# A change to a kernel

A Trainium2 kernel in Tile. Each change is traced through the code before it is run; then its result is given, and at the end why.

## The inputs

From the reference program:

~~~python
kernel_name = 'mk_conv_attn_hybrid_d2_conv_nchw256_c1d509'
~~~

The reference program's inputs, by name, type and shape:

~~~text
x: float32 [8, 256, 32, 32]
L0_conv_wq: float32 [4, 64, 64]
L0_conv_wk: float32 [4, 64, 64]
L0_conv_wv: float32 [4, 64, 64]
L0_conv_w_off_dw: float32 [64, 1, 6, 6]
L0_conv_b_off_dw: float32 [64]
L0_conv_w_off_pw: float32 [2, 64]
L0_conv_cpb_w1: float32 [64, 2]
L0_conv_cpb_b1: float32 [64]
L0_conv_cpb_w2: float32 [64, 64]
L0_conv_cpb_b2: float32 [64]
L0_conv_cpb_w3: float32 [1, 64]
L0_conv_cpb_b3: float32 [1]
L0_conv_w_out: float32 [256, 256]
L0_conv_b_out: float32 [256]
L1_attn_q_weight: float32 [256, 256]
L1_ffn_router_w: float32 [8, 256]
L1_ffn_w1: float32 [8, 256, 256]
L1_ffn_b1: float32 [8, 256]
L1_ffn_w2: float32 [8, 256, 256]
L1_ffn_b2: float32 [8, 256]
~~~

## The kernel

This version passes the check below. Parts that the changes do not touch are left out, as marked.

~~~python
from contextlib import ExitStack
import numpy as np
import concourse.bass as bass
import concourse.tile as tile
from concourse import mybir
from concourse._compat import with_exitstack
F32 = mybir.dt.float32
I32 = mybir.dt.int32
AF = mybir.ActivationFunctionType
ALU = mybir.AluOpType
AX = mybir.AxisListType
PSUM = bass.MemoryType.PSUM
P = 128
C = 256
H = W = 32
N = H * W
NJ = 64
KS = 6
E = 8
Q = 256
EPS = 1e-5
SLOTS = 256
TILES = (2 * N + E * (SLOTS - 1)) // SLOTS
_PAR = [
    ("wq", 256), ("wk", 256), ("wv", 256), ("wo", 512), ("w2", 128), ("z3", 47),
    ("dw", 36), ("dwb", 1), ("pw", 4), ("w1x", 1), ("w1y", 1), ("cb1", 1), ("cb2", 1), ("cb3", 1),
    ("bo", 2), ("rw", 64),
# ... lines 28 to 35 stand in the diff
    for name, n in spec:
        out[name] = slice(at, at + n)
        at += n
    return out, at
PAR, NPAR = _columns(_PAR)
CST, NCST = _columns(_CST)
STEPS = 128
# ... lines 43 to 48 stand in the diff
        tc.add_manual_dep(
            ins, before.name,
            mybir.DependencyInfo(mybir.DependencyClass.NoSync, mybir.DependencyReason.DATA),
            reason="in order",
        )
    for ins in tc.nc.cur_bb.bb.instructions:
        before, others = last.get(ins.engine), loose.setdefault(ins.engine, [])
        if before is not None and (ins.name in free or not others):
            after(ins, before)
        if ins.name in free:
            others.append(ins)
        else:
            for other in others:
                after(ins, other)
# ... lines 63 to 76 stand in the diff
    abpool = ctx.enter_context(tc.tile_pool(name="ab", bufs=2))
    dram = ctx.enter_context(tc.tile_pool(name="dram", bufs=3, space=bass.MemoryType.DRAM))
    ps_s = ctx.enter_context(tc.tile_pool(name="ps_s", bufs=1, space=PSUM))
    ps_h = ctx.enter_context(tc.tile_pool(name="ps_h", bufs=2, space=PSUM))
    ps_a = ctx.enter_context(tc.tile_pool(name="ps_a", bufs=1, space=PSUM))
# ... lines 82 to 89 stand in the diff
        return ps_m.tile([P, 512], F32, tag="ps", name=name)
    def tokens(name):
        return big(name).rearrange("p a (m d) -> p (a m) d", d=C)
    def acc(name):
        return ps_a.tile([P, 512], F32, tag="acc", name=name)
    attending = False
    def aside(name):
        return psum(name) if attending else acc(name)
    def xin(b):
        return x[b].rearrange("(k p) h w -> p k (h w)", p=P)
    xb0 = big("xb")
    nc.sync.dma_start(out=xb0, in_=xin(0))
    cs = cpool.tile([P, NCST], F32, name="cs")
    nc.scalar.dma_start(out=cs, in_=cst)
    pr_ = cpool.tile([P, NPAR], F32, name="pr_")
# ... lines 105 to 118 stand in the diff
    wo = par_("wo").rearrange("p (k o) -> p k o", k=2)
    rw = par_("rw").rearrange("p (k e) -> p k e", k=2)
    base = cst_("base")
    rev = cst_("rev")
    pw = par_("pw")
    pwf = cpool.tile([P, 4, 32], F32, name="pwf")
    nc.vector.tensor_copy(pwf, pw.unsqueeze(2).to_broadcast([P, 4, 32]))
    frames = [cpool.tile([P, 2, H + 2, W + 2], F32, name=f"qp{n}") for n in range(2)]
    for qp in frames:
        nc.gpsimd.memset(qp, 0.0)
    kvd = cpool.tile([P, 2, P], F32, name="kvd")
# ... lines 130 to 136 stand in the diff
    nc.vector.tensor_copy(lin_[:, 0:1], lp[:, 0:1])
    nc.vector.tensor_copy(lin_[:, 1:2], par_("cb2"))
    lp = psum("lin")
# ... lines 140 to 150 stand in the diff
        return slice(q * Q, (q + 1) * Q)
    def run(steps):
        for _ in steps:
            pass
    xss = [nc.dram_tensor(f"xs{n}", [TILES * SLOTS, C], F32, kind="Internal").ap() for n in range(2)]
    power = cpool.tile([P, 8], F32, name="power")
    nc.vector.memset(power, -0.5)
# ... lines 158 to 166 stand in the diff
        for k in range(2):
            for h in range(2):
                nc.vector.bn_stats(stats[:, k, h, :], xb[:, k, halves(h)])
            nc.vector.bn_aggr(mv[:, k, :], stats[:, k, :, :].rearrange("p h s -> p (h s)"))
            yield 0
        gm = aside("gm")
        nc.tensor.matmul(gm[:, 0:2], lhsT=cst_("gavg"), rhs=mv[:, :, 0], start=True, stop=True)
        gmean = small.tile([P, 2], F32, name="gmean")
# ... lines 175 to 237 left out
        nc.vector.tensor_scalar(ft, gk[:, 512:640], -1.0, cst_("gq"), ALU.mult, ALU.add)
        fl = one.tile([P, 2 * NJ], F32, name="fl")
        nc.scalar.activation(fl, ft, AF.Abs)
        nc.scalar.activation(fl, fl, AF.Ln, bias=1.0)
# ... lines 242 to 256 left out
        st["fd"] = fd
        c3 = small.tile([P, 2, 2, 16], F32, name="c3")
        fdv = fd.rearrange("k (m q) (x h g y) -> q g m k h x y", q=4, x=2, h=2, g=2)
        for q in range(4):
            for g in range(2):
                r0 = 32 * q + 16 * g
                for k in range(2):
                    nc.sync.dma_start(out=c3[r0 : r0 + 16, k], in_=fdv[q, g, :, k, :, 1, :])
# ... lines 265 to 274 stand in the diff
        nc.scalar.activation(hx, hx, AF.Relu, bias=1.0, scale=-1.0)
        yield 0
        wt = big("wt")
        wt = wt.rearrange("p a (t f) -> p (a t) f", f=256)
        cy = cst_("cy")
        for t in range(0, 10, 2):
            if t:
                w2_ = wt[:, t - 2 : t, :]
                nc.gpsimd.tensor_tensor(w2_, w2_, hx.unsqueeze(1).to_broadcast([P, 2, 256]), ALU.mult)
            if t < 8:
                for u in (t, t + 1):
                    nc.scalar.activation(wt[:, u, :], gk[:, 256:512], AF.Abs, bias=cy[:, u : u + 1])
                w2_ = wt[:, t : t + 2, :]
                nc.scalar.activation(w2_, w2_, AF.Relu, bias=1.0, scale=-1.0)
                yield 0
        xt = big("xt")
        xt = xt.rearrange("p a (t k c) -> p (a t) k c", k=2, c=P)
        for u in range(4):
            tp = aside("tp")
            tpv = tp.rearrange("p (t k c) -> p t k c", k=2, c=P)
            for t in range(2):
# ... lines 296 to 302 stand in the diff
            for t in range(8):
                nc.tensor.matmul(
                    kv[:, k * P : (k + 1) * P], lhsT=xt[:, t, k, :], rhs=wt[:, t, k * P : (k + 1) * P],
                    start=(t == 0), stop=(t == 7),
                )
        for g in range(2):
            d = slice(g * 64, (g + 1) * 64)
# ... lines 310 to 321 left out
        kd = small.tile([P, 2, P], F32, name="kd")
        nc.vector.tensor_scalar(kd, kp[:, 0:256].rearrange("p (k j) -> p k j", k=2), 0.125, None, ALU.mult)
        vt = small.tile([P, 2, P], F32, name="vt")
        nc.vector.tensor_copy(vt, kp[:, 256:512].rearrange("p (k j) -> p k j", k=2))
# ... lines 326 to 331 stand in the diff
        nc_ = abpool.tile([P, 2, 8, 16], F32, name="nc")
        taf = ta.rearrange("p s g x -> p s (g x)")
        nbf = nb.rearrange("p s g y -> p s (g y)")
        ss = slice(part * 16, (part + 1) * 16)
        for r in range(2):
            rs = slice(64 * r, 64 * r + 64)
            nc.sync.dma_start(out=taf[rs], in_=fd[k, r, ss, 0:64].partition_broadcast(64))
            nc.sync.dma_start(out=nbf[rs], in_=fd[k, r, ss, 64 + 32 * h : 96 + 32 * h].partition_broadcast(64))
        def scale():
            nc.scalar.activation(taf, taf, AF.Identity, bias=par_("cb1"), scale=par_("w1x"))
            nc.vector.tensor_scalar(nbf, nbf, par_("w1y"), -1.0, ALU.mult, ALU.mult)
        def second():
            cps = [psum("cp") for _ in range(2)]
# ... lines 345 to 366 stand in the diff
    def second_layer(h1, nc_):
        h2p = ps_h.tile([P, 2, 512], F32, tag="h2p", name="h2p")
        for r, g in ((0, 0), (1, 1), (0, 1), (1, 0)):
            rs, gs = slice(64 * r, 64 * r + 64), slice(64 * g, 64 * g + 64)
            nc.tensor.matmul(
                h2p[gs, r, :], lhsT=par_("w2")[rs, gs], rhs=h1[rs, g].rearrange("p y x -> p (y x)"),
                start=True, stop=True, tile_position=(64 * r, 64 * g),
            )
        h2 = hpool.tile([P, 2, 512], F32, name="h2", bufs=8)
# ... lines 376 to 383 left out
    def third_layer(st, k, h, part, h2s):
        if part == 0:
            st["sim"] = ps_s.tile([P, 512], F32, tag="sim", name="sim")
# ... lines 387 to 403 left out
        ss = low("ss", (P, 512))
# ... lines 405 to 409 left out
    def softmax(st, k, h, ss, o, bank):
        ex = low("ex", (P, 4, 128))
        def each_head(src, op, name):
            part = small.tile([P, 32], F32, name=name + "p")
            nc.vector.tensor_reduce(part, src.rearrange("p c (j m) -> p (c j) m", m=16), AX.X, op)
            head = small.tile([P, 8], F32, name=name)
            nc.vector.tensor_reduce(
                head.rearrange("p (c g) -> p c g", g=2),
                part.rearrange("p (c q g) -> p c g q", q=4, g=2), AX.X, op,
            )
            return head
        def combine(src, head, op):
            for c in range(4):
                nc.vector.tensor_tensor(
                    ex[:, c].rearrange("p (q g m) -> p q g m", q=4, g=2),
                    src[:, c].rearrange("p (q g m) -> p q g m", q=4, g=2),
                    head[:, 2 * c : 2 * c + 2].unsqueeze(1).unsqueeze(3).to_broadcast([P, 4, 2, 16]), op,
                )
        def turn(src, name):
            tp = bank(name)
            for i in range(4):
                nc.tensor.transpose(tp[:, i * P : (i + 1) * P], src[:, i * P : (i + 1) * P], ident)
            return tp
        lt = turn(ss, "lt").rearrange("p (c j) -> p c j", j=128)
        combine(lt, each_head(lt, ALU.max, "mx"), ALU.subtract)
        nc.scalar.activation(ex, ex, AF.Exp)
        yield 0.6
        sm = each_head(ex, ALU.add, "sm")
        nc.vector.reciprocal(sm, sm)
        combine(ex, sm, ALU.mult)
        yield 0
        at = low("at", (P, 512))
        nc.scalar.copy(at, turn(ex.rearrange("p c j -> p (c j)"), "at_"))
        yield 0.6
        ov = bank("ov")
# ... lines 445 to 511 stand in the diff
                    nc.tensor.matmul(
                        qs, lhsT=qwt[:, k, e * P : (e + 1) * P], rhs=tn[:, k, halves(h)],
                        start=(k == 0), stop=(k == 1),
# ... lines 515 to 522 stand in the diff
                q, mp = divmod(n, 4)
                ap = psum("ap").rearrange("p (u i) -> p u i", u=2)
                for u in range(2):
                    m0 = (2 * mp + u) * P
                    for k in range(2):
                        nc.tensor.matmul(
                            ap[:, u, :], lhsT=tn[:, k, m0 : m0 + P], rhs=qt[:, k, quarter(q)],
                            start=(k == 0), stop=(k == 1),
                        )
                sg_, sg = sg, low("sg")
# ... lines 533 to 540 stand in the diff
                    vp = acc("vp").rearrange("p (i c) -> p i c", i=2)
                for u in range(2):
                    m = 2 * mp + u
                    for i in range(2):
                        nc.tensor.matmul(
                            vp[:, i, :], lhsT=sg_[:, u, i * P : (i + 1) * P], rhs=tt[:, m, :],
                            start=(m == 0 and i == 0), stop=(m == 7), skip_group_check=True,
                        )
# ... lines 549 to 589 stand in the diff
                    tc.declare_no_dep(sent.ins, group=group, reason="other slots")
# ... lines 591 to 716 stand in the diff
        tiles = {}
        def fetch(t):
            e = nc.sync.value_load(rt["expert"][0:1, t : t + 1], min_val=0, max_val=E - 1)
            f1 = wpool.tile([P, 2 * C + 2], F32, name="w1")
# ... lines 721 to 727 stand in the diff
        fetch(0)
        yield
        for n in range(TILES + 2):
            if n >= 2:
                _, f2, ht = tiles.pop(n - 2)
                yp = psum("yp").rearrange("p (s c) -> p s c", s=2)
                for s in range(2):
                    for f in range(2):
                        nc.tensor.matmul(
                            yp[:, s, :], lhsT=ht[:, f, s * P : (s + 1) * P], rhs=f2[:, f * C : (f + 1) * C],
# ... lines 738 to 744 stand in the diff
            if n + 1 < TILES:
                fetch(n + 1)
            if 1 <= n <= TILES:
                f1, _, xg = tiles[n - 1]
                hp = psum("hp").rearrange("p (f i) -> p f i", f=2)
                for f in range(2):
                    for k in range(2):
                        nc.tensor.matmul(
                            hp[:, f, :], lhsT=f1[:, k * C + f * P : k * C + (f + 1) * P], rhs=xg[:, k, :],
# ... lines 754 to 759 left out
            if n < TILES:
                xl = tiles[n][2]
                tp = acc("tp").rearrange("p (k i) -> p k i", k=2)
# ... lines 763 to 771 left out
        for n in range(11):
            if n >= 4 and n % 2 == 0:
                xl = xc.pop(n // 2 - 2)
                tp = psum("op").rearrange("p (k i) -> p k i", k=2)
# ... lines 776 to 783 left out
            if 2 <= n < 10:
                m = n - 2
                gs, xl = got.pop(m), xc[m // 2][:, m % 2, :]
                for c in range(2):
                    nc.vector.scalar_tensor_tensor(xl, gs[:, c, :], rt["w"][c][:, m : m + 1], xl, ALU.mult, ALU.add)
            if n < 8:
                if n % 2 == 0:
                    xc[n // 2] = low("xc")
# ... lines 792 to 801 stand in the diff
        def __init__(self, prep_steps):
            self.prep, self.taken, self.waiting, self.left = prep_steps, 0, [], True
        def step(self, due, held=False):
            while self.waiting and not held:
                if next(self.waiting[0], self) is not self:
                    return
                self.waiting.pop(0)
            if self.left and self.taken < due:
                self.taken += 1
                self.left = next(self.prep, self) is not self
        def finish(self):
            while self.left or self.waiting:
                self.step(1 << 30)
    sts, os_, xres = [{} for _ in range(NB)], {}, {}
    run(prep(xb0, frames[0], sts[0]))
    total = NB * STEPS
    table, scale, second = terms(sts[0], 0, 0, 0)
    scale()
    second()
    h1s = [first_layer(table, n) for n in range(2)]
    h2s, side = [], None
    main, mixtures = iter(()), []
# ... lines 824 to 835 stand in the diff
        if ss is None:
            return None
# ... lines 838 to 844 stand in the diff
        xres[b] = big("x")
        nc.sync.dma_start(out=xres[b], in_=xin(b))
    def mix():
        if mixtures and next(mixtures[0], mixtures) is mixtures:
            mixtures.pop(0)
    for n in range(NB * TURNS):
        b, i = divmod(n, TURNS)
        if i == 0:
            steps = iter(())
            if b + 1 < NB:
                xb = big("xb")
                nc.sync.dma_start(out=xb, in_=xin(b + 1))
                steps = prep(xb, frames[(b + 1) % 2], sts[b + 1])
            side = Side(steps)
        if b == 0 and i in (8, 16):
            nc.sync.dma_start(
# ... lines 861 to 868 stand in the diff
                b_, k_, h_ = place(ahead)
                coming, scale, second = terms(sts[b_], k_, h_, ahead // 16 % 2)
            elif n % 8 == 5:
                scale()
            elif n % 8 == 6:
                second()
            elif n % 8 == 7:
                table = coming
        h1s_ = h1s
        if n + 1 < NB * TURNS:
            h1s = [first_layer(table, (2 * n + 2 + r) % 16) for r in range(2)]
# ... lines 880 to 894 stand in the diff
        if i == TURNS - 1:
            side.finish()
    logits(total - 1)
    for _ in main:
        mix()
    while mixtures:
# ... lines 901 to 908 left out
def _params(i):
# ... lines 910 to 912 left out
    wide = np.zeros((P, 47), np.float32)
# ... lines 914 to 917 left out
    w2 = i["L0_conv_cpb_w2"].T
# ... lines 919 to 938 left out
    return np.concatenate([cols[n] for n, _ in _PAR], 1)
def _constants():
    p = np.arange(P)
    j = np.arange(NJ)
    grid = np.stack([j % 8, j // 8])
    cols = {
        "ident": np.eye(P),
        "gavg": (p[:, None] // 8 == p[None, :] // 8) / 8.0,
        "base": np.broadcast_to(np.repeat(grid[:, None, :], 4, 1).reshape(1, 512), (P, 512)),
        "basef": np.tile(grid[(p // 32) % 2], (1, 2)),
        "gq": (2.0 * (p % 32) / 31.0 - 1.0)[:, None],
# ... lines 950 to 961 stand in the diff
    i = {k: np.asarray(v) for k, v in inputs.items()}
    def rows(a):
        return a.reshape(E, 2, P, C).transpose(0, 2, 1, 3).reshape(E, P, 2 * C)
# ... lines 965 to 972 stand in the diff
    from concourse.bass_utils import run_bass_kernel_spmd
    arrays = {k: np.ascontiguousarray(v) for k, v in arrays_of(inputs).items()}
    nc = bacc.Bacc("TRN2", target_bir_lowering=False, num_devices=1)
    args = [
        nc.dram_tensor(name, a.shape, mybir.dt.from_np(a.dtype), kind="ExternalInput").ap()
        for name, a in arrays.items()
    ]
    out = nc.dram_tensor("out_x", arrays["in_x"].shape, F32, kind="ExternalOutput").ap()
# ... lines 981 to 984 left out
~~~

## The check

Each version is built for the chip and then run in the instruction-level simulator with its race detector on. The run must end, and the outputs must be finite and agree with the reference within bounds. A version can fail by a data race, a semaphore race, a deadlock, NaN or inf, wrong values, a read of memory that it has not written, or a refusal by the build. The simulator fills memory that was never written with NaN and refuses most reads of bytes that still belong to an earlier tile. Tile gives a tile its slot at its first write; tiles of one tag take their slots in the order in which the code first writes them, while other ready work may be reordered; a deadlock over slots is found when the kernel is built.

## Change 1, to the kernel above

~~~diff
--- before.py
+++ after.py
@@ -28,8 +28,8 @@
 ]
 _CST = [
     ("ident", 128), ("gavg", 128), ("base", 512), ("basef", 128),
-    ("gq", 1), ("cx", 1), ("cy", 8), ("rev", 64), ("eps", 1),
-    ("ones", 128), ("before", 128), ("full", 32), ("upto", 64), ("tiles", 8 * TILES),
+    ("gq", 1), ("cx", 1), ("cy", 8), ("rev", 64),
+    ("ones", 128), ("before", 128), ("full", 256), ("tiles", (E - 1) * TILES), ("form", 4),
 ]
 def _columns(spec):
     at, out = 0, {}
@@ -43,6 +43,9 @@
 TURNS = STEPS // 2
 BEFORE = 8
 CONV = BEFORE + KS * KS // 2
+def second_form(table, n):
+    every = 4 if table == 3 else 2
+    return n % every == every - 1
 def in_order(tc, free):
     last, loose = {}, {}
     def after(ins, before):
@@ -63,14 +66,13 @@
             others.clear()
             last[ins.engine] = ins
 @with_exitstack
-def tile_conv_attn_hybrid(ctx: ExitStack, tc: tile.TileContext, x, par, qw, w1, w2_, b2, cst, out):
+def tile_conv_attn_hybrid(ctx: ExitStack, tc: tile.TileContext, x, par, qw, w1, w2_, cst, out):
     nc = tc.nc
     NB = x.shape[0]
     cpool = ctx.enter_context(tc.tile_pool(name="const", bufs=1))
     one = ctx.enter_context(tc.tile_pool(name="one", bufs=1))
     small = ctx.enter_context(tc.tile_pool(name="small", bufs=2))
     t8 = ctx.enter_context(tc.tile_pool(name="t8", bufs=7))
-    t4 = ctx.enter_context(tc.tile_pool(name="t4", bufs=1))
     t2 = ctx.enter_context(tc.tile_pool(name="t2", bufs=11))
     hpool = ctx.enter_context(tc.tile_pool(name="h", bufs=1))
     wpool = ctx.enter_context(tc.tile_pool(name="w", bufs=3))
@@ -82,8 +84,6 @@
     ps_m = ctx.enter_context(tc.tile_pool(name="ps_m", bufs=2, space=PSUM))
     def big(name):
         return t8.tile([P, 2, N], F32, tag="t8", name=name)
-    def mid(name, shape=(P, N)):
-        return t4.tile(list(shape), F32, tag="t4", name=name)
     def low(name, shape=(P, 2, Q)):
         return t2.tile(list(shape), F32, tag="t2", name=name)
     def psum(name):
@@ -105,14 +105,11 @@
     nc.scalar.dma_start(out=pr_, in_=par)
     qwt = cpool.tile([P, 2, C], F32, name="qwt")
     nc.sync.dma_start(out=qwt, in_=qw.rearrange("(k p) e -> p k e", p=P))
-    b2t = cpool.tile([E, C], F32, name="b2t")
-    nc.sync.dma_start(out=b2t, in_=b2)
     def par_(name):
         return pr_[:, PAR[name]]
     def cst_(name):
         return cs[:, CST[name]]
     ident = cst_("ident")
-    eps = cst_("eps")
     wq = par_("wq").rearrange("p (k o) -> p k o", k=2)
     wk = par_("wk").rearrange("p (k o) -> p k o", k=2)
     wv = par_("wv").rearrange("p (k o) -> p k o", k=2)
@@ -130,7 +127,6 @@
     nc.gpsimd.memset(kvd, 0.0)
     ncb2 = cpool.tile([P, 1], F32, name="ncb2")
     nc.vector.tensor_scalar(ncb2, par_("cb2"), -1.0, None, ALU.mult)
-    lin = cpool.tile([P, 2], F32, name="lin")
     lin_ = cpool.tile([P, 2], F32, name="lin_")
     lp = psum("lin")
     nc.tensor.matmul(lp[:, 0:1], lhsT=par_("w2"), rhs=par_("w1y"), start=True, stop=True)
@@ -140,11 +136,9 @@
     nc.tensor.matmul(
         lp[:, 0:2], lhsT=par_("z3")[:, 15:16].to_broadcast([P, P]), rhs=lin_, start=True, stop=True
     )
-    even, odd = slice(0, 64), slice(64, 128)
-    nc.vector.memset(lin[even, 0:1], 0.0)
-    nc.vector.tensor_copy(lin[even, 1:2], par_("cb3")[even])
-    nc.vector.tensor_copy(lin[odd, 0:1], lp[odd, 0:1])
-    nc.vector.tensor_tensor(lin[odd, 1:2], lp[odd, 1:2], par_("cb3")[odd], ALU.add)
+    lin = cpool.tile([P, 2, 4], F32, name="lin")
+    nc.vector.tensor_scalar(lin[:, 0], cst_("form"), lp[:, 0:1], None, ALU.mult)
+    nc.vector.tensor_scalar(lin[:, 1], cst_("form"), lp[:, 1:2], par_("cb3"), ALU.mult, ALU.add)
     def halves(h):
         return slice(h * 512, (h + 1) * 512)
     def quarter(q):
@@ -158,9 +152,10 @@
     sents = set()
     zero = low("zero", (P, C))
     nc.vector.memset(zero, 0.0)
-    run0, run1, run2 = (cpool.tile([P, 12, E], F32, name=f"run{n}") for n in range(3))
-    for r in (run0, run1, run2):
-        nc.vector.memset(r, 0.0)
+    chosen = cpool.tile([P, 9, E], F32, name="chosen")
+    nc.vector.memset(chosen, 0.0)
+    ends = cpool.tile([P, 9], F32, name="ends")
+    nc.vector.memset(ends, 0.0)
     def prep(xb, qp, st):
         stats = small.tile([P, 2, 2, 6], F32, name="stats")
         mv = small.tile([P, 2, 2], F32, name="mv")
@@ -265,10 +260,9 @@
         st["c3"] = c3
         yield 0.2
         yield 0
-        nc.vector.tensor_scalar(
-            c3.rearrange("p k h y -> p (k h y)"), c3.rearrange("p k h y -> p (k h y)"),
-            lin[:, 0:1], lin[:, 1:2], ALU.mult, ALU.add,
-        )
+        for kh in range(4):
+            ch = c3[:, kh // 2, kh % 2]
+            nc.vector.tensor_scalar(ch, ch, lin[:, 0, kh : kh + 1], lin[:, 1, kh : kh + 1], ALU.mult, ALU.add)
         nc.vector.tensor_scalar(gk[:, 0:512], gk[:, 0:512], 1.0, 16.0, ALU.add, ALU.mult)
         hx = one.tile([P, 256], F32, name="hx")
         nc.scalar.activation(hx, gk[:, 0:256], AF.Abs, bias=cst_("cx"))
@@ -296,7 +290,7 @@
                 for k in range(2):
                     c0 = (2 * u + t) * P
                     nc.tensor.transpose(tpv[:, t, k, :], xn[:, k, c0 : c0 + P], ident)
-            nc.vector.tensor_copy(xt[:, 2 * u : 2 * u + 2], tpv)
+            nc.scalar.copy(xt[:, 2 * u : 2 * u + 2], tpv)
             yield 0.6
         kv = aside("kv")
         for k in range(2):
@@ -326,6 +320,9 @@
         st.update(kd=kd, vt=vt, qp=qp)
         yield 1
     def terms(st, k, h, part):
+        number = 4 * k + 2 * h + part
+        steps = [n for n in range(16) if second_form(number, n)]
+        take, most = slice(steps[0], None, steps[1] - steps[0]), 16 * len(steps)
         fd = st["fd"].rearrange("k (s r) f -> k r s f", r=2)
         ta = abpool.tile([P, 16, 2, 32], F32, name="ta")
         nb = abpool.tile([P, 16, 2, 16], F32, name="nb")
@@ -345,22 +342,23 @@
             for r, g in ((0, 0), (1, 1), (0, 1), (1, 0)):
                 rs, gs = slice(64 * r, 64 * r + 64), slice(64 * g, 64 * g + 64)
                 nc.tensor.matmul(
-                    cps[r][gs, 0:P], lhsT=par_("w2")[rs, gs], rhs=nb[rs, 1::2, g, :],
+                    cps[r][gs, 0:most], lhsT=par_("w2")[rs, gs], rhs=nb[rs, take, g, :],
                     start=True, stop=True, tile_position=(64 * r, 64 * g),
                 )
             for r in range(2):
                 nc.scalar.activation(
-                    nc_[:, r].rearrange("p s y -> p (s y)"), cps[r][:, 0:P], AF.Identity, bias=ncb2
-                )
-        return (ta, nb, nc_), scale, second
+                    nc_[:, r, 0 : len(steps)].rearrange("p s y -> p (s y)"), cps[r][:, 0:most], AF.Identity,
+                    bias=ncb2,
+                )
+        return (ta, nb, nc_, steps), scale, second
     def first_layer(terms_, n):
-        ta, nb, _ = terms_
+        ta, nb, nc_, steps = terms_
         h1 = hpool.tile([P, 2, 16, W], F32, name="h1", bufs=4)
         a = ta[:, n].unsqueeze(2).to_broadcast([P, 2, 16, W])
         b = nb[:, n].unsqueeze(3).to_broadcast([P, 2, 16, W])
-        if n % 2:
+        if n in steps:
             nc.vector.tensor_tensor(h1, a, b, ALU.max)
-            return h1, terms_[2][:, :, n // 2]
+            return h1, nc_[:, :, steps.index(n)]
         nc.gpsimd.tensor_tensor(h1, a, b, ALU.subtract)
         nc.scalar.activation(h1, h1, AF.Relu)
         return h1, None
@@ -445,67 +443,72 @@
         nc.tensor.matmul(ov, lhsT=st["vt"][:, k, :], rhs=at, start=True, stop=True)
         nc.vector.tensor_copy(o[:, k, halves(h)], ov)
         yield 0.85
-    def statistics(src, mv, pair):
-        for m in (2 * pair, 2 * pair + 1):
-            s6 = small.tile([P, 6], F32, name="ls6")
-            nc.vector.bn_stats(s6, src[:, m, :])
-            nc.vector.bn_aggr(mv[:, m, :], s6)
-    def normalize(src, dst, mv):
-        rs = small.tile([P, 8], F32, name="lrs")
+    def statistics(src, mv):
+        s6 = small.tile([P, 6], F32, name="ls6")
+        nc.vector.bn_stats(s6, src)
+        nc.vector.bn_aggr(mv, s6)
+    def factors(mv, n):
+        rs = small.tile([P, n], F32, name="lrs")
         nc.vector.tensor_scalar(rs, mv[:, :, 1], EPS, None, ALU.add)
-        nc.gpsimd.tensor_tensor(rs, rs, power, ALU.pow)
-        sh = small.tile([P, 8], F32, name="lsh")
+        nc.gpsimd.tensor_tensor(rs, rs, power[:, 0:n], ALU.pow)
+        sh = small.tile([P, n], F32, name="lsh")
         nc.vector.scalar_tensor_tensor(sh, mv[:, :, 0], -1.0, rs, ALU.mult, ALU.mult)
-        for m in range(8):
-            if m % 4 == 0:
-                yield
+        return rs, sh
+    def normalize(src, dst, m0, by):
+        rs, sh = by
+        for m in range(rs.shape[1]):
             nc.scalar.activation(
-                dst[:, m, :], src[:, m, :], AF.Identity, bias=sh[:, m : m + 1], scale=rs[:, m : m + 1]
+                dst[:, m0 + m, :], src[:, m0 + m, :], AF.Identity, bias=sh[:, m : m + 1], scale=rs[:, m : m + 1]
             )
-    def by_channels(src, dst):
-        for h in range(2):
+    def attention(b, st, o, rt):
+        nonlocal attending
+        x = xres.pop(b)
+        x1, tt, tn, qt = None, None, None, None
+        def residual_bias(h):
+            for k in range(2):
+                xh = x[:, k, halves(h)]
+                nc.scalar.activation(xh, xh, AF.Identity, bias=par_("bo")[:, k : k + 1])
+        def to_query(h):
+            nonlocal x1, tt, tn, qt
+            if h == 0:
+                x1 = tokens("x1")
+            for pair in (2 * h, 2 * h + 1):
+                wp = psum("wp").rearrange("p (u c) -> p u c", u=2)
+                for u in range(2):
+                    ts = slice((2 * pair + u) * P, (2 * pair + u + 1) * P)
+                    for k in range(2):
+                        nc.tensor.matmul(
+                            wp[:, u, :], lhsT=o[:, k, ts], rhs=wo[:, k, :],
+                            start=(u == 0 and k == 0), stop=False, skip_group_check=True,
+                        )
+                    for k in range(2):
+                        nc.tensor.matmul(
+                            wp[:, u, k * P : (k + 1) * P], lhsT=x[:, k, ts], rhs=ident,
+                            start=False, stop=True, skip_group_check=True,
+                        )
+                nc.scalar.copy(x1[:, 2 * pair : 2 * pair + 2, :], wp)
+            yield
+            mv = small.tile([P, 4, 2], F32, name="lmv")
+            for u in range(4):
+                statistics(x1[:, 4 * h + u, :], mv[:, u, :])
+            by = factors(mv, 4)
+            yield
+            if h == 0:
+                tt = tokens("tt")
+            normalize(x1, tt, 4 * h, by)
+            yield
+            if h == 0:
+                tn = big("tn")
             for k in range(2):
                 tp = psum("bp")
                 for m in range(4):
                     nc.tensor.transpose(
-                        tp[:, m * P : (m + 1) * P], src[:, 4 * h + m, k * P : (k + 1) * P], ident
+                        tp[:, m * P : (m + 1) * P], tt[:, 4 * h + m, k * P : (k + 1) * P], ident
                     )
-                nc.scalar.copy(dst[:, k, halves(h)], tp)
-            yield
-    def attention(b, st, last, o, rt):
-        nonlocal attending
-        x = xres.pop(b)
-        for k, _ in enumerate(softmax(st, 1, 1, last, o, psum)):
-            if k < 2:
-                nc.scalar.activation(x[:, k, :], x[:, k, :], AF.Identity, bias=par_("bo")[:, k : k + 1])
-            yield
-        x1 = tokens("x1")
-        mv = small.tile([P, 8, 2], F32, name="lmv")
-        for pair in range(4):
-            wp = psum("wp").rearrange("p (u c) -> p u c", u=2)
-            for u in range(2):
-                ts = slice((2 * pair + u) * P, (2 * pair + u + 1) * P)
-                for k in range(2):
-                    nc.tensor.matmul(
-                        wp[:, u, :], lhsT=o[:, k, ts], rhs=wo[:, k, :],
-                        start=(u == 0 and k == 0), stop=False, skip_group_check=True,
-                    )
-                for k in range(2):
-                    nc.tensor.matmul(
-                        wp[:, u, k * P : (k + 1) * P], lhsT=x[:, k, ts], rhs=ident,
-                        start=False, stop=True, skip_group_check=True,
-                    )
-            nc.scalar.copy(x1[:, 2 * pair : 2 * pair + 2, :], wp)
-            if pair % 2:
-                yield
-                statistics(x1, mv, pair - 1)
-                statistics(x1, mv, pair)
-        tt = tokens("tt")
-        yield from normalize(x1, tt, mv)
-        tn = big("tn")
-        yield from by_channels(tt, tn)
-        qt = big("qt")
-        for h in range(2):
+                nc.scalar.copy(tn[:, k, halves(h)], tp)
+            yield
+            if h == 0:
+                qt = big("qt")
             for e in range(2):
                 qs = psum("q1")
                 for k in range(2):
@@ -515,8 +518,58 @@
                     )
                 nc.scalar.copy(qt[:, e, halves(h)], qs)
             yield
+        residual_bias(0)
+        yield
+        yield from to_query(0)
+        while "last" not in st:
+            yield
+        for n, _ in enumerate(softmax(st, 1, 1, st["last"], o, psum)):
+            if n == 1:
+                residual_bias(1)
+            yield
+        yield from to_query(1)
+        ut = tokens("ut")
+        lqs = low("lqs", (P, Q))
+        xu = dram.tile([N, C], F32, name="xu")
+        uns = []
+        def finish(q):
+            mv = small.tile([P, 2, 2], F32, name="lmv2")
+            for u in range(2):
+                statistics(x1[:, 2 * q + u, :], mv[:, u, :])
+            by = factors(mv, 2)
+            yield
+            normalize(x1, ut, 2 * q, by)
+            yield
+            pair = slice(2 * q, 2 * q + 2)
+            nc.gpsimd.tensor_tensor(x1[:, pair, :], x1[:, pair, :], ut[:, pair, :], ALU.add)
+            nc.sync.dma_start(out=xu.rearrange("(m p) c -> p m c", p=P)[:, pair, :], in_=x1[:, pair, :])
+            tp = psum("bp").rearrange("p (k i) -> p k i", k=2)
+            for k in range(2):
+                for u in range(2):
+                    nc.tensor.transpose(
+                        tp[:, k, u * P : (u + 1) * P], ut[:, 2 * q + u, k * P : (k + 1) * P], ident
+                    )
+            un = low("un")
+            nc.scalar.copy(un, tp)
+            uns.append(un)
+            yield
+            if q % 2:
+                lq = psum("lq")
+                for k in range(2):
+                    for p_ in (q - 1, q):
+                        nc.tensor.matmul(
+                            lq[32 * p_ : 32 * p_ + 32, 0:Q], lhsT=rw[:, k, :], rhs=uns[p_][:, k, :],
+                            start=(k == 0), stop=(k == 1), tile_position=(0, 32 * p_),
+                        )
+                rows = slice(32 * q - 32, 32 * q + 32)
+                nc.scalar.copy(lqs[rows], lq[rows, 0:Q])
+                yield
+        finishing = []
+        def others():
+            for f in list(finishing):
+                if next(f, f) is f:
+                    finishing.remove(f)
         attending = True
-        mv = small.tile([P, 8, 2], F32, name="lmv")
         sg = None
         for n in range(17):
             if n < 16:
@@ -533,8 +586,6 @@
                 nc.scalar.activation(sg, ap, AF.Sigmoid)
             else:
                 sg_, sg = sg, None
-            if n % 4 == 1 and n > 1:
-                statistics(x1, mv, n // 4 - 1)
             if sg_ is not None:
                 q, mp = divmod(n - 1, 4)
                 if mp == 0:
@@ -549,41 +600,20 @@
                 if mp == 3:
                     xs = x1[:, 2 * q : 2 * q + 2, :]
                     nc.vector.tensor_tensor(xs, xs, vp, ALU.add)
-            if n % 3 != 1:
+                    finishing.append(finish(q))
+            if n % 3:
                 yield
+                others()
+        while finishing:
+            yield
+            others()
+        yield from route(lqs, rt)
         attending = False
-        statistics(x1, mv, 3)
-        ut = tokens("ut")
-        yield from normalize(x1, ut, mv)
-        un = big("un")
-        yield from by_channels(ut, un)
-        xu = dram.tile([N, C], F32, name="xu")
-        xuv = xu.rearrange("(m p) c -> p m c", p=P)
         xs, group = xss[b % 2], f"slots{b}"
-        rt.update(xs=xs, xu=xu)
-        for n, _ in enumerate(route(un, rt)):
-            if n < 4:
-                pair = slice(2 * n, 2 * n + 2)
-                nc.gpsimd.tensor_tensor(x1[:, pair, :], x1[:, pair, :], ut[:, pair, :], ALU.add)
-            yield
-        ct = rt.pop("ct")
         for m in range(8):
-            if m % 2 == 0 and m < 4:
-                for pair in (m, m + 1):
-                    yp = psum("yp").rearrange("p (u c) -> p u c", u=2)
-                    for u in range(2):
-                        c0 = (2 * pair + u) * P
-                        nc.tensor.matmul(
-                            yp[:, u, :], lhsT=ct[:, c0 : c0 + P], rhs=b2t,
-                            start=(u == 0), stop=True, skip_group_check=True,
-                        )
-                    xp = x1[:, 2 * pair : 2 * pair + 2, :]
-                    nc.vector.tensor_tensor(xp, xp, yp, ALU.add)
-                    nc.sync.dma_start(out=xuv[:, 2 * pair : 2 * pair + 2, :], in_=xp)
             for c in range(2):
-                col = 8 * c + m
                 sent = nc.gpsimd.indirect_dma_start(
-                    out=xs[:, :], out_offset=bass.IndirectOffsetOnAxis(ap=rt["slot"][:, col : col + 1], axis=0),
+                    out=xs[:, :], out_offset=bass.IndirectOffsetOnAxis(ap=rt["slot"][:, c, m : m + 1], axis=0),
                     in_=ut[:, m, :], in_offset=None,
                 )
                 if m or c:
@@ -591,126 +621,79 @@
                 tc.add_to_no_dep_group(group, sent.ins)
                 sents.add(sent.ins.name)
             yield
-    def route(un, rt):
-        def t(name, shape=(P, 8, E)):
-            return one.tile(list(shape), F32, name=name)
-        def s(name):
-            return one.tile([P, 8], F32, name=name)
+        rt.update(xs=xs, xu=xu)
+    def route(lqs, rt):
         def wide(a):
             return a.unsqueeze(2).to_broadcast([P, 8, E])
         def held(name, shape, dtype=F32):
-            return small.tile(list(shape), dtype, name=name, bufs=3)
+            return small.tile(list(shape), dtype, name=name)
         revv = rev.rearrange("p (m e) -> p m e", e=E)
-        lq = psum("lq")
-        for k in range(2):
-            for q in range(4):
-                nc.tensor.matmul(
-                    lq[32 * q : 32 * q + 32, 0:Q], lhsT=rw[:, k, :], rhs=un[:, k, quarter(q)],
-                    start=(k == 0), stop=(k == 1), tile_position=(0, 32 * q),
-                )
-        lqs = low("lqs", (P, Q))
-        nc.scalar.copy(lqs, lq[:, 0:Q])
-        yield 1
-        lp = psum("lp")
+        bank = acc("lp")
+        def part(n, size=64):
+            a = bank[:, Q + 64 * n : Q + 64 * n + size]
+            return a.rearrange("p (m e) -> p m e", e=E) if size == 64 else a
         for c in range(2):
-            nc.tensor.transpose(lp[:, c * P : (c + 1) * P], lqs[:, c * P : (c + 1) * P], ident)
-        pb = t("pb")
+            nc.tensor.transpose(bank[:, c * P : (c + 1) * P], lqs[:, c * P : (c + 1) * P], ident)
+        lg = part(0)
         nc.vector.tensor_copy(
-            pb.rearrange("p (q c) e -> p q c e", c=2),
-            lp[:, 0:Q].rearrange("p (c q e) -> p q c e", c=2, q=4)[:, :, :, 0:E],
+            lg.rearrange("p (q c) e -> p q c e", c=2),
+            bank[:, 0:Q].rearrange("p (c q e) -> p q c e", c=2, q=4)[:, :, :, 0:E],
         )
-        m0 = s("m0")
-        nc.vector.tensor_reduce(m0, pb, AX.X, ALU.max)
-        nc.vector.tensor_tensor(pb, pb, wide(m0), ALU.subtract)
-        nc.scalar.activation(pb, pb, AF.Exp)
-        yield 0.3
         def pick(name):
-            m = held("m" + name, (P, 8))
-            nc.vector.tensor_reduce(m, pb, AX.X, ALU.max)
-            oh = t("oh" + name)
-            nc.vector.tensor_tensor(oh, pb, wide(m), ALU.is_equal)
-            nc.vector.tensor_tensor(oh, oh, revv, ALU.mult)
-            first = s("f" + name)
-            nc.vector.tensor_reduce(first, oh, AX.X, ALU.max)
-            nc.vector.tensor_tensor(oh, revv, wide(first), ALU.is_equal)
+            m = one.tile([P, 8], F32, name="m" + name)
+            nc.vector.tensor_reduce(m, lg, AX.X, ALU.max)
+            eq, first = part(1), part(2, 8)
+            nc.vector.tensor_tensor(eq, lg, wide(m), ALU.is_equal)
+            nc.vector.tensor_tensor(eq, eq, revv, ALU.mult)
+            nc.vector.tensor_reduce(first, eq, AX.X, ALU.max)
+            oh = one.tile([P, 8, E], F32, name="oh" + name)
+            nc.vector.tensor_tensor(oh, wide(first), revv, ALU.is_equal)
             return m, oh
-        nc.vector.tensor_reduce(m0, pb, AX.X, ALU.add)
-        nc.vector.reciprocal(m0, m0)
-        nc.vector.tensor_tensor(pb, pb, wide(m0), ALU.mult)
         m1, oh1 = pick("1")
-        yield 0
-        nc.vector.scalar_tensor_tensor(pb, oh1, -2.0, pb, ALU.mult, ALU.add)
+        yield
+        nc.vector.scalar_tensor_tensor(lg, oh1, -1e30, lg, ALU.mult, ALU.add)
         m2, oh2 = pick("2")
-        nc.vector.tensor_tensor(run0[:, 4:12], oh1, oh2, ALU.add)
-        yield 0
-        inc = t("inc")
-        nc.vector.tensor_tensor(run1[:, 4:12], run0[:, 4:12], run0[:, 3:11], ALU.add)
-        nc.vector.tensor_tensor(run2[:, 4:12], run1[:, 4:12], run1[:, 2:10], ALU.add)
-        nc.vector.tensor_tensor(inc, run2[:, 4:12], run2[:, 0:8], ALU.add)
-        den = s("den")
-        nc.vector.tensor_tensor(den, m1, m2, ALU.add)
-        nc.vector.tensor_scalar(den, den, 1e-12, None, ALU.max)
-        nc.vector.reciprocal(den, den)
-        nc.vector.tensor_tensor(m1, m1, den, ALU.mult)
-        nc.vector.tensor_tensor(m2, m2, den, ALU.mult)
-        yield 0
-        cnt = psum("cnt")
-        cv = cnt[:, 0:64].rearrange("p (m e) -> p m e", e=E)
-        nc.tensor.matmul(cv, lhsT=cst_("before"), rhs=run0[:, 4:12], start=True, stop=False, skip_group_check=True)
-        nc.tensor.matmul(cv, lhsT=cst_("ones"), rhs=inc, start=False, stop=True, skip_group_check=True)
-        nc.tensor.matmul(cnt[:, 64:72], lhsT=cst_("ones"), rhs=inc[:, 7, :], start=False, stop=True, skip_group_check=True)
-        before = t("before")
-        nc.vector.tensor_copy(before, cv)
-        need = t("need", (P, E, 4))
+        nc.vector.tensor_tensor(chosen[:, 0:8], oh1, oh2, ALU.add)
+        nc.vector.tensor_tensor(m1, m1, m2, ALU.subtract)
+        ws = [held(f"weight{c}", (P, 8)) for c in range(2)]
+        for c in range(2):
+            nc.scalar.activation(ws[c], m1, AF.Sigmoid, scale=1.0 - 2.0 * c)
+        yield
+        cnt = psum("cnt")[:, 0:72].rearrange("p (m e) -> p m e", e=E)
+        nc.tensor.matmul(cnt, lhsT=cst_("before"), rhs=chosen, start=True, stop=False, skip_group_check=True)
+        for m in range(8):
+            nc.tensor.matmul(
+                cnt[:, m + 1 :, :], lhsT=cst_("ones"),
+                rhs=chosen[:, m].unsqueeze(1).to_broadcast([P, 8 - m, E]),
+                start=False, stop=(m == 7), skip_group_check=True,
+            )
+        need = one.tile([P, E, E, 4], F32, name="need")
         nc.vector.tensor_tensor(
-            need, cnt[:, 64:72].unsqueeze(2).to_broadcast([P, E, 4]),
-            cst_("full").rearrange("p (e n) -> p e n", n=4), ALU.is_gt,
+            need, cnt[:, 8, :].unsqueeze(1).unsqueeze(3).to_broadcast([P, E, E, 4]),
+            cst_("full").rearrange("p (e f n) -> p e f n", e=E, f=E), ALU.is_gt,
         )
-        need_ = s("need_")
-        nc.vector.tensor_reduce(need_, need, AX.X, ALU.add)
-        upto = t("upto")
+        nc.vector.tensor_reduce(ends[:, 1:9], need.rearrange("p e f n -> p e (f n)"), AX.X, ALU.add)
+        at = part(3)
+        nc.vector.scalar_tensor_tensor(
+            at, ends[:, 0:8].unsqueeze(1).to_broadcast([P, 8, E]), float(SLOTS), cnt[:, 0:8, :], ALU.mult, ALU.add
+        )
+        place = one.tile([P, 2, 8], F32, name="place")
+        for c, oh in enumerate((oh1, oh2)):
+            nc.vector.tensor_tensor(part(1), at, oh, ALU.mult)
+            nc.vector.tensor_reduce(place[:, c], part(1), AX.X, ALU.add)
+        slot = held("slot", (P, 2, 8), I32)
+        nc.vector.tensor_copy(slot, place)
+        which = one.tile([P, TILES, E - 1], F32, name="which")
         nc.vector.tensor_tensor(
-            upto, need_.unsqueeze(1).to_broadcast([P, E, E]), cst_("upto").rearrange("p (e f) -> p e f", f=E), ALU.mult
+            which, ends[:, 1:8].unsqueeze(1).to_broadcast([P, TILES, E - 1]),
+            cst_("tiles").rearrange("p (t e) -> p t e", e=E - 1), ALU.is_le,
         )
-        end = s("end")
-        nc.vector.tensor_reduce(end, upto, AX.X, ALU.add)
-        yield 0.8
-        cw = t("cw")
-        nc.vector.tensor_tensor(cw, oh1, wide(m1), ALU.mult)
-        cw2 = t("cw2")
-        nc.vector.tensor_tensor(cw2, oh2, wide(m2), ALU.mult)
-        nc.vector.tensor_tensor(cw, cw, cw2, ALU.add)
-        base = s("base")
-        nc.vector.tensor_tensor(base, end, need_, ALU.subtract)
-        at = t("place")
-        nc.vector.scalar_tensor_tensor(
-            at, base.unsqueeze(1).to_broadcast([P, 8, E]), float(SLOTS), before, ALU.mult, ALU.add
-        )
-        place = t("place_", (P, 16))
-        for c, oh in enumerate((oh1, oh2)):
-            nc.vector.tensor_tensor(oh, oh, at, ALU.mult)
-            nc.vector.tensor_reduce(place[:, 8 * c : 8 * c + 8], oh, AX.X, ALU.add)
-        slot = held("slot", (P, 16), I32)
-        nc.vector.tensor_copy(slot, place)
-        yield 0
-        which = t("which", (P, TILES, E))
-        nc.vector.tensor_tensor(
-            which, end.unsqueeze(1).to_broadcast([P, TILES, E]),
-            cst_("tiles").rearrange("p (t e) -> p t e", e=E), ALU.is_le,
-        )
-        expert = t("expert", (P, TILES))
-        nc.vector.tensor_reduce(expert, which, AX.X, ALU.add)
-        nc.vector.tensor_scalar(expert, expert, float(E - 1), None, ALU.min)
-        expert_ = held("expert_", (P, TILES), I32)
-        nc.vector.tensor_copy(expert_, expert)
-        ct = t4.tile([E, N], F32, tag="t4", name="ct")
-        for h in range(2):
-            cp = psum("cp")
-            for m in range(4):
-                nc.tensor.transpose(cp[0:E, m * P : (m + 1) * P], cw[:, 4 * h + m, :], ident)
-            nc.vector.tensor_copy(ct[:, halves(h)], cp[0:E, :])
-        yield 1
-        rt.update(ct=ct, slot=slot, expert=expert_, w=(m1, m2))
+        whose = one.tile([P, TILES], F32, name="whose")
+        nc.vector.tensor_reduce(whose, which, AX.X, ALU.add)
+        expert = held("expert", (P, TILES), I32)
+        nc.vector.tensor_copy(expert, whose)
+        yield
+        rt.update(slot=slot, expert=expert, w=ws)
     def experts(b, rt):
         xs, xu, slot = rt["xs"], rt["xu"], rt["slot"]
         yv = dram.tile([TILES * SLOTS, C], F32, name="ys")
@@ -721,7 +704,7 @@
             nc.sync.dma_start(out=f1, in_=w1[bass.ds(e, 1)].rearrange("e p c -> (e p) c"))
             xl = low("xl")
             nc.sync.dma_start(out=xl, in_=xs[t * SLOTS : (t + 1) * SLOTS, :].rearrange("(s p) c -> p s c", p=P))
-            f2 = wpool.tile([P, 2 * C], F32, name="w2")
+            f2 = wpool.tile([P, 3 * C], F32, name="w2")
             nc.sync.dma_start(out=f2, in_=w2_[bass.ds(e, 1)].rearrange("e p c -> (e p) c"))
             tiles[t] = [f1, f2, xl]
         yield
@@ -738,7 +721,9 @@
                             start=(f == 0), stop=(f == 1),
                         )
                 yt = low("yt")
-                nc.vector.tensor_copy(yt, yp)
+                nc.vector.tensor_tensor(
+                    yt, yp, f2[:, 2 * C :].unsqueeze(1).to_broadcast([P, 2, C]), ALU.add
+                )
                 nc.sync.dma_start(
                     out=yv[(n - 2) * SLOTS : (n - 1) * SLOTS, :].rearrange("(s p) c -> p s c", p=P), in_=yt
                 )
@@ -792,10 +777,9 @@
                     nc.sync.dma_start(out=xc[n // 2], in_=xu.rearrange("(m p) c -> p m c", p=P)[:, n : n + 2, :])
                 got[n] = low("gs")
                 for c in range(2):
-                    col = 8 * c + n
                     nc.gpsimd.indirect_dma_start(
                         out=got[n][:, c, :], out_offset=None, in_=yv[:, :],
-                        in_offset=bass.IndirectOffsetOnAxis(ap=slot[:, col : col + 1], axis=0),
+                        in_offset=bass.IndirectOffsetOnAxis(ap=slot[:, c, n : n + 1], axis=0),
                     )
             yield
     class Side:
@@ -824,12 +808,11 @@
     def place(t):
         b, s = divmod(t, STEPS)
         return b, s // 64, s // 32 % 2
-    def routed(b, st, ss, o):
+    def routed(b, st, o):
         rt = {}
-        yield from attention(b, st, ss, o, rt)
+        yield from attention(b, st, o, rt)
         mixtures.append(experts(b, rt))
     def logits(t):
-        nonlocal main
         b, k, h = place(t)
         ss = third_layer(sts[b], k, h, t // 4 % 8, h2s[:4])
         del h2s[:4]
@@ -838,7 +821,7 @@
         if (k, h) == (0, 0):
             os_[b] = big("o")
         if (k, h) == (1, 1):
-            main = routed(b, sts[b], ss, os_.pop(b))
+            sts[b]["last"] = ss
         else:
             return softmax(sts[b], k, h, ss, os_[b], aside)
     def residual(b):
@@ -861,8 +844,11 @@
                 out=xss[i // 8 - 1].rearrange("(t p) c -> p t c", p=P),
                 in_=zero.unsqueeze(1).to_broadcast([P, TILES * SLOTS // P, C]),
             )
-        if i == 60:
+        if i == 44:
             residual(b)
+        elif i == 53:
+            run(main)
+            main = routed(b, sts[b], os_.pop(b))
         ahead = (n // 8 + 1) * 16
         if ahead < total:
             if n % 8 == 1:
@@ -880,15 +866,13 @@
         h2s += [second_layer(*h1) for h1 in h1s_]
         ready = n % 2 == 0 and n and logits(2 * n - 1)
         next(main, None)
-        if i < 12:
+        if i < 10:
             side.step(min(i - 1, BEFORE))
-        elif i < 24:
-            side.step(BEFORE + 2 * (i - 11) - 1)
-            side.step(BEFORE + 2 * (i - 11))
-        elif i < 37:
-            side.step(CONV, held=i > 27)
+        elif i < 21:
+            for _ in range(2):
+                side.step(CONV)
         else:
-            side.step(CONV + i - 36)
+            side.step(CONV + i - 20)
         if ready:
             side.waiting.append(ready)
         mix()
@@ -950,12 +934,18 @@
         "cx": (-0.5 - p % 32)[:, None],
         "cy": -0.5 - (4 * np.arange(8)[None, :] + p[:, None] // 32),
         "rev": np.broadcast_to(np.tile(E - np.arange(E), 8)[None, :], (P, 64)),
-        "eps": np.full((P, 1), EPS),
         "ones": np.ones((P, P)),
-        "before": (p[:, None] < p[None, :]) - 1.0,
-        "full": np.broadcast_to(np.tile(SLOTS * np.arange(4), E)[None, :], (P, 32)),
-        "upto": np.broadcast_to((np.arange(E)[None, :] <= np.arange(E)[:, None]).reshape(1, 64), (P, 64)),
-        "tiles": np.broadcast_to(np.repeat(np.arange(TILES), E)[None, :], (P, 8 * TILES)),
+        "before": p[:, None] < p[None, :],
+        "full": np.broadcast_to(
+            np.where(
+                (np.arange(E)[None, :] <= np.arange(E)[:, None])[:, :, None], SLOTS * np.arange(4.0), 4.0 * N
+            ).reshape(1, 256),
+            (P, 256),
+        ),
+        "tiles": np.broadcast_to(np.repeat(np.arange(TILES), E - 1)[None, :], (P, (E - 1) * TILES)),
+        "form": np.array(
+            [[second_form(2 * kh + s // 16, s % 16) for kh in range(4)] for s in 2 * (p % 16) + p // 64]
+        ),
     }
     return np.concatenate([cols[n].astype(np.float32) for n, _ in _CST], 1)
 def arrays_of(inputs):
@@ -965,8 +955,9 @@
     b1 = i["L1_ffn_b1"].reshape(E, 2, P).transpose(0, 2, 1)
     return {
         "in_x": i["x"], "in_par": _params(i), "in_qw": i["L1_attn_q_weight"],
-        "in_w1": np.concatenate([rows(i["L1_ffn_w1"]), b1], 2), "in_w2": rows(i["L1_ffn_w2"]),
-        "in_b2": i["L1_ffn_b2"], "in_cst": _constants(),
+        "in_w1": np.concatenate([rows(i["L1_ffn_w1"]), b1], 2),
+        "in_w2": np.concatenate([rows(i["L1_ffn_w2"]), np.broadcast_to(i["L1_ffn_b2"][:, None], (E, P, C))], 2),
+        "in_cst": _constants(),
     }
 def kernel(**inputs):
     import concourse.bacc as bacc
~~~

### Trace

1. The hunks, in order.
- Constants: `eps` and `upto` go; `full` grows to 256, `tiles` becomes 7*TILES, `form` (4) is new.
- `second_form` is new. The `b2` argument, `mid` and pool `t4` go.
- `lin` becomes `[P, 2, 4]`, built with two `tensor_scalar`; `even`/`odd` go.
- `run0..2` become `chosen [P,9,E]` and `ends [P,9]`, both zeroed.
- `c3` is scaled once per (k,h). The `xt` copy moves to ScalarE.
- `terms`/`first_layer` use a list `steps`.
- `statistics`, `normalize` and `attention` are rewritten by halves and quarters, with `factors` new, the low tile `lqs` taken over from `route`, and `un` now a low tile.
- `route` works in one `acc` bank and the per-token `ct` bias goes. `f2` widens to 3*C and `yt` adds the bias.
- `slot` becomes `[P,2,8]`. `main` starts at i == 53, `residual` at 44, and the side pacing changes.
- Host arrays follow.

2. Form table. `terms` splits rows as `(s r)`, r=2, and `c3` as `(m q)`, q=4, so row 4m+q = 2s+r gives s = 2m + q//2. With p = 32q+16g+m this is `2 * (p % 16) + p // 64`, exactly the host expression. The table number is 4k+2h+part = 2*kh + s//16, as in `second_form(2 * kh + s // 16, s % 16)`. For p=70: m=6, q=2, s=13, n=13, odd, so form 1. In table 3 (kh=1, part 1) only n=3,7,11,15 count. A form of 0 yields (0, cb3) and 1 yields (lp0, lp1+cb3), the old even and odd values.

3. Is a part of `nc_` read unwritten in table 3? `steps` has 4 entries, `most`=64, and the write covers `nc_[:, r, 0 : len(steps)]`; the read is `nc_[:, :, steps.index(n)]`, index at most 3. For other tables there are 8 entries and 128 columns. `take` is 1::2 or 3::4, matching the index order. This closes.

4. Operand legality in `lin`: `lp[:, 1:2]` is a PSUM pointer scalar on VectorE with an SBUF tensor input, both scalars F32. The Trainium skill's VectorE page requires one dtype for two pointer scalars, which holds.

5. Prefix counts. The first matmul covers all 72 columns with start=True, setting their bits. Then for m=0 `cnt[:, 1:]` gains the column sum of `chosen[:, 0]`; for m=3 rows 4..8; for m=7 row 8 only. Row m therefore holds the earlier blocks plus strictly earlier partitions; `before` lost its -1, which is right because the sum is now exclusive. `chosen[:, 8]` stays zero, so row 8 is the total. Rows 0..7 never see stop=True; per the Trainium skill's PSUM page `last_mm` has no effect, and `skip_group_check=True` is passed.

6. Ends and experts. `full` gives 0,256,512,768 where f <= e and 4096 elsewhere; a count is at most 1024, so masked entries add nothing and the rest give the rounded-up tile count. `ends[:, 1+e]` is an inclusive end and `ends[:, 0:8]` the base, so `at` = 256*base + count. `which` compares the seven ends 1..7 with t; the sum is at most 7, so the old min is unnecessary. TILES = 4088//256 = 15, and 7*15 = 105 columns match.

7. PSUM operands in `route`. The bank uses columns 0..255, then 256+64n, ending at 512 for n=3. Do any two PSUM tensor inputs meet? `eq` takes `lg` and SBUF `m`; `oh` takes `first` and `revv`; the `-1e30` op takes SBUF `oh1` and `lg`; `at` takes SBUF `ends` and `cnt`; `part(1)` takes `at` and SBUF `oh`. Always one, all on VectorE. GpSimd gets none.

8. Weights: the softmax of two logits renormalised is sigmoid(l1-l2) and sigmoid(l2-l1), as scale 1.0 and -1.0 give. Each expert output, with b2 added, is multiplied by its own weight, so adding b2 to each expert output equals the old `ct` term. `f2` is 768 wide and the host concatenates 512+256. `yt` takes one PSUM input.

9. Is `o` complete for `to_query(0)`? Logits for t=95 appear at i=48 and are queued after that turn's step. The softmax yields at 49, 50, 51 and 52, the `ov` copy being before the fourth yield. `main` starts at 53 with the bias and reads `o` at 54. Columns 0..511 suffice for pairs 0 and 1.

10. Can `main` stall on `last`? `to_query(0)` yields at 54..58 and it waits from 59. `logits(127)` runs at the next batch's i=0, before `next(main, None)`. For the last batch `logits(total - 1)` precedes `for _ in main`. `run(main)` at 53 meets a finished generator (step 11).

11. The single `acc` slot. Softmax takes i=0..3, `to_query(1)` 4..8, and the loop from 9 with eleven yields to 19. The last `finish` runs 20..24 and `route` takes `acc("lp")` at 24, ending at 26. `attending` is True from 9 until 27, so `aside` uses `ps_m`. Sends run 27..34 and experts start at 35, about 30 steps, ending near i=1 of the following batch. The next `vp` comes at 9. No expert `tp` falls between a `vp` first write and its add.

12. The seven `t8` slots. At the next i=0: x, o, x1, tt, tn, qt plus the new xb make 7. Would a prep tile be an eighth before x and o are read for the last time? `side.step(min(i - 1, BEFORE))` gives prep calls 1, 2 and 3 at i=2, 3, 4; calls 1 and 2 are statistics only. At i=4 `to_query(1)` reads x and o before the side step. Later `ut` joins, and near i=18 the new `o` is written while x1, tt, tn, qt and ut live: 7 with one prep tile. Whether prep then holds one or two big tiles is in left-out lines.

13. `t2`: `lqs`, two `un`, two `sg` and three softmax tiles are about 8 of 11. `uns` are read at odd q and then free.

14. `lq`: the k loop over two quadrants starts each at k=0, in separate 32-partition quadrants. Rows 0..63 are copied at q=1 and 64..127 at q=3, all before `route` transposes `lqs`.

15. `finish` order: `vp` is added first, then statistics, `ut`, x1+ut, and the DMA to `xu`, each on tracked tiles. `lrs` and `lsh` have two buffers and one turn of life. `small` tiles for `route` drop to two buffers: batch b's are last read near i=1 of b+2, and batch b+2's come later still.

16. Space: +3 KiB for `f2` and 592 bytes of constants, against 4 KiB from `t4`, 1 KiB from `b2t` and 828 bytes from the run tiles. It falls. Removed names such as `eps` or `mid` have no printed reader left.

17. Weighing. No printed line gives a wrong value, an unordered access or an illegal operand. The riskiest accesses are the `t8` slots, tight at 7 around i=0..4 and i=18; the first is closed by `side.step(min(i - 1, BEFORE))`, the second leans on left-out prep lines. The forecast is a pass, with a slot deadlock as the chief remaining risk.

Verdict before the run: it passes the check (chance of passing: 79 in 100).

### Result

The version passed the check.

## Why change 1 passed

A near version deadlocked:

~~~text
DeadlockException: Deadlock detected!
Tile fp_3657 (needed by I-3658, InstMatmult from kernel.py::242) is waiting for a slot of tag 'acc' of pool 'ps_a' (bufs=1); all of that tag's slots are held by lp_3603.
If the tiles on a line above must be live at the same time, raise bufs= for their tag or give some of them another tag.
  line 972, in kernel: with tile.TileContext(nc) as tc:
~~~

From that version to this one:

~~~diff
--- before.py
+++ after.py
@@ -605,9 +605,9 @@
                 yield
                 others()
-        attending = False
         while finishing:
             yield
             others()
         yield from route(lqs, rt)
+        attending = False
         xs, group = xss[b % 2], f"slots{b}"
         for m in range(8):
~~~

The tight place is the single `acc` slot: `ps_a` has `bufs=1`. `route` takes it with `bank = acc("lp")` and holds it across two yields, because `part(0)` is reread by the second `pick` and `part(3)` and `part(1)` are written after the `cnt` matmuls. In those gaps the main loop steps the side work, whose PSUM tile there, `fp`, comes from `aside`: `return psum(name) if attending else acc(name)`. In the passing version `attending = False` stands after `yield from route(lqs, rt)`, so tiles taken meanwhile go to `ps_m`, which has two buffers.

The near version cleared the flag before the `finishing` loop. A side tile then asked for `acc` while `lp` held it: the message has `fp_3657`, needed by a matmul, waiting for a slot "held by lp_3603". The wait cannot end if `lp`'s last uses need work that is ordered after that matmul. The likely cycle is on TensorE: the `cnt` matmuls, which `lp`'s final parts need through `ends` and `at`, come later in code order than the `fp` matmul, and `in_order` ties an engine's instructions together. The message names the held slot; the `cnt` link is an inference. That one tag's tiles are first written in code order is Tile's rule, given in the check.

On a chip. No chip run of this version is shown, and a pass in the simulator leaves that open.

The trace in hindsight. The forecast was right. Step 11 decided it: `lp` held from 24 to 26 while "`attending` is True from 9 until 27, so `aside` uses `ps_m`". The near run shows that line is essential. Step 17 ranked `t8` as riskiest, though, and step 11 did not spell out that `lp` blocks any other `acc` tile between `route`'s yields. Step 12 rested on left-out prep lines; the pass settles, for the build and simulator, that seven `t8` slots suffice.

To carry over. When a helper that yields comes to hold a one-buffer tile across its yields, check that the flag steering interleaved work to another pool stays set until the tile's last use.
